# Four-stage graph network forward pass over 6250 nodes and 106250 edges

A Trainium2 kernel in raw Bass, and a series of changes to it. Each change is traced through the code, then its result is given.

The kernel sorts two edge lists into tiles of 128 edges per node block and then makes seven passes over such a list. In each pass GpSimd gathers source rows from `table[p]` by indirect DMA, TensorE multiplies every tile of rows with a one-hot or weighted matrix into PSUM, and VectorE adds the product to the block of `acc` that the number read from `block_of` selects. ScalarE refills the index ring, scales the attention weights and applies the edge activations. Between the passes, node stages update `x_nm`, take statistics, normalise it and write the next table through SyncE. Counting semaphores order the engines inside a stage, and `end_stage` lets all five engines drain and meet between stages.

## The inputs

The reference program's inputs, by name, type and shape:

~~~text
x: float32 [6250, 128]
src: int32 [106250]
dst: int32 [106250]
L0_gnn_lin_w: float32 [128, 128]
L0_gnn_lin_b: float32 [128]
L0_gnn_weight: float32 [3, 128, 128]
L0_gnn_w_ih: float32 [384, 128]
L0_gnn_w_hh: float32 [384, 128]
L0_gnn_b_ih: float32 [384]
L0_gnn_b_hh: float32 [384]
L1_gnn_hyperedge_weight: float32 [6250]
L1_gnn_W: float32 [128, 128]
L1_gnn_b: float32 [128]
L1_gnn_gamma: float32 [128]
L1_gnn_beta: float32 [128]
L2_gnn_kernel: float32 [128, 128]
L2_gnn_kernel1: float32 [128, 128]
L2_gnn_kernel2: float32 [128, 128]
L2_gnn_gamma: float32 [128]
L2_gnn_beta: float32 [128]
L3_gnn_We1: float32 [256, 128]
L3_gnn_be1: float32 [128]
L3_gnn_We2: float32 [128, 128]
L3_gnn_be2: float32 [128]
L3_gnn_Wn1: float32 [256, 128]
L3_gnn_bn1: float32 [128]
L3_gnn_Wn2: float32 [128, 128]
L3_gnn_bn2: float32 [128]
~~~

## The kernel

This version passes the check below. Parts that the changes do not touch are left out, as marked.

~~~python
from contextlib import ExitStack
import concourse.bass as bass
from concourse import mybir
F32 = mybir.dt.float32
I32 = mybir.dt.int32
I16 = mybir.dt.int16
U8 = mybir.dt.uint8
ALU = mybir.AluOpType
ACT = mybir.ActivationFunctionType
AX_X = mybir.AxisListType.X
P = 128
N = 6250
E = 106250
NB = (N + P - 1) // P
NBP = 52
NP = NBP * P
CB = 2
CN = CB * P
NODE_ITERS = NP // (2 * CN)
EC = 832
E_FULL = E // EC
E_REST = E - E_FULL * EC
CH = 8
T = -(-((E + NB * (P - 1)) // P) // (2 * CH)) * 2 * CH
PASS_ITERS = T // (2 * CH)
TP = T + 2 * CH
W = 132
SC = 16
SCATTER_ITERS = EC // (2 * SC)
PAD_NODE = 63 * P
PAD_LOCAL = 255
MASKB = 128
ST = 250
NST = N // ST
EPS = 1e-5
GRU_LAYERS = 3
class Count:
    def __init__(self, sem, base):
        self.sem, self.base = sem, base
def wait(eng, sem, value):
    if isinstance(value, int) and value <= 0:
        return
    if isinstance(sem, Count):
        eng.wait_ge(sem.sem, value + sem.base)
    else:
        eng.wait_ge(sem, value)
def turns(eng, count, body):
    body(0)
    with eng.Fori(1, count) as i:
        body(i)
def gnn(nc, d):
    ctx = ExitStack()
    with ctx:
        def sb(name, shape, dt=F32):
            return ctx.enter_context(nc.sbuf_tensor(name, shape, dt))
        def sem(name):
            return ctx.enter_context(nc.semaphore(name))
        def dram(name, shape, dt=F32):
            return nc.dram_tensor(name, shape, dt, kind="Internal").ap()
# ... lines 60 to 87 left out
        ps = ctx.enter_context(nc.psum_tensor("ps", [P, 8, 512], F32))
# ... lines 89 to 102 left out
        packed = [acc[:, (6 + k) * EC:(7 + k) * EC].bitcast(I32) for k in range(2)]
        mask = big[:, 0:NB * EC // 4].bitcast(U8).rearrange("p (b c) -> p b c", c=EC)
        m0 = NB * EC // 4
        blk_f = big[:, m0:m0 + EC]
        pos = x_fm[:, 0:EC]
# ... lines 108 to 111 left out
        diag = big[:, m0 + EC + 2 * MASKB:m0 + EC + 3 * MASKB]
        tiny = big[:, m0 + EC + 3 * MASKB:m0 + EC + 3 * MASKB + 8]
        tiny_i = big[:, m0 + EC + 3 * MASKB + 8:m0 + EC + 3 * MASKB + 16].bitcast(I32)
        tile_iota = x_fm[:, 4 * EC:4 * EC + T]
        tile_ge = x_fm[:, 4 * EC + T:4 * EC + 2 * T]
        sel_blocks = x_fm[:, 4 * EC + 2 * T:4 * EC + 2 * T + P]
        assert 4 * EC + 2 * T + P <= NP
        trash = stage[:, 16 * P:16 * P + EC - E_REST].bitcast(I32)
        fill = stage[:, 20 * P:20 * P + T].bitcast(I32)
        h0_slots = m0 + EC + 3 * MASKB + 16
        assert h0_slots + 6 * CN <= 2 * NP
        list_in = stage[:, 0:T].bitcast(I32)
        raw_w = stage[:, 0:10 * P].rearrange("p (m f) -> p m f", f=P)
        tr_w = stage[:, 10 * P:16 * P].rearrange("p (m f) -> p m f", f=P)
        edge_list = [dram(f"edge_list{k}", (P * T + EC, 1), I32) for k in range(2)]
        widths = [P, P, P, P + 1, P + 1, P + 3, P]
        table = [dram(f"table{p}", (NP, w)) for p, w in enumerate(widths)]
        degree_row = dram("degree_row", (NP, 1))
        stage_end = sem("stage_end")
        boundary = {}
        def end_stage(eng, nc_eng):
            boundary[eng] = boundary.get(eng, 0) + 1
            nc_eng.drain().then_inc(stage_end, 1)
            eng.wait_ge(stage_end, 5 * boundary[eng])
        row_landed = [sem(f"row_landed{s}") for s in range(2 * CH)]
        rows_opened = sem("rows_opened")
        made = {}
        def S(name):
            if name not in made:
                made[name] = sem(name)
            return made[name]
        NC = 2 * NODE_ITERS
        moves = {"idx_ready": TP // CH, "summed": T, "added": T, "hot_ready": T // CH + 1, "acc_zero": 1,
# ... lines 145 to 147 left out
        def Q(name, p):
            before = p
            if name == "hot_ready":
                before = sum(m != "att" for m in MODES[:p])
            return Count(S(name), moves.get(name, 0) * before)
        LISTS = [0, 0, 0, 0, 1, 1, 0]
        MODES = ["fm", "fm", "fm", "nm", "nm", "att", "edge"]
        def cslice(c):
            return bass.ds(c * CN, CN)
        def bslice(c):
            return bass.ds(c * CB, CB)
        ring_ohT = stage[:, 0:CH * P].rearrange("p (t e) -> p t e", e=P)
        ring_e = stage[:, CH * P:3 * CH * P].rearrange("p (t e) -> p t e", e=P)
        u1_rows = big[:, 0:NP]
        u2_rows = big[:, NP:2 * NP]
        q_nm = big[:, 0:NP]
        def groups(w):
            per = 512 // w
            return [(g, range(g * per, min((g + 1) * per, CH))) for g in range(-(-CH // per))]
        def psum_sum(h, u, w):
            per = 512 // w
            return ps[:, h * -(-CH // per) + u // per, (u % per) * w:(u % per + 1) * w]
        def pass_pool(p, pool):
            idx_ready, summed = Q("idx_ready", p), Q("summed", p)
            def body(i):
                for h in range(2):
                    wait(pool, idx_ready, 2 * i + h + 1)
                    pool.sem_inc(rows_opened, 1)
                    if not isinstance(i, int):
                        wait(pool, summed, 2 * CH * i + CH * h - CH)
                        pool.sem_inc(rows_opened, 1)
                    for u in range(CH):
                        s = h * CH + u
                        nc.gpsimd.indirect_dma_start(
                            rows[:, s, 0:widths[p]], None, table[p][0:N, :],
                            bass.IndirectOffsetOnAxis(idx_ring[:, s:s + 1], 0),
                        ).then_inc(row_landed[s], 16)
            turns(pool, PASS_ITERS, body)
        def pass_act(p, act):
            k, mode = LISTS[p], MODES[p]
            idx_ready, summed = Q("idx_ready", p), Q("summed", p)
            for h in range(2):
                nc.scalar.copy(idx_ring[:, h * CH:(h + 1) * CH],
                               gather_idx[k][:, h * CH:(h + 1) * CH]).then_inc(idx_ready.sem, 1)
            def body(i):
                for h in range(2):
                    c = 2 * i + h
                    if mode == "att":
                        blk = [act.value_load(block_of[k][0:1, bass.ds(CH * c + u, 1)], min_val=0,
                                              max_val=NB - 1) for u in range(CH)]
                        for u in range(CH):
                            s = h * CH + u
                            wait(act, row_landed[s], 16 * (PASS_ITERS * p + i + 1))
                            nc.scalar.activation(onehot[:, s, :], u1_rows[:, bass.ds(blk[u] * P, P)],
                                                 ACT.Copy, scale=rows[:, s, 129:130]
                                                 ).then_inc(Q("scaled", p).sem, 1)
                    if mode == "edge":
                        for g in range(2):
                            wait(act, Q("flipped", p), 2 * c + g + 1)
                            nc.scalar.copy(ring_ohT[:, 4 * g:4 * g + 4, :].rearrange("p t e -> p (t e)"), ps[:, 4 + g, :]
                                           ).then_inc(Q("flip_copied", p).sem, 1)
                        for g in range(2):
                            wait(act, Q("edge_pre", p), 2 * c + g + 1)
                            nc.scalar.activation(ring_e[:, h * CH + 4 * g:h * CH + 4 * g + 4, :]
                                                 .rearrange("p t e -> p (t e)"), ps[:, 6 + g, :], ACT.Relu
                                                 ).then_inc(Q("edge_act", p).sem, 1)
                    wait(act, summed, CH * c + CH)
                    nc.scalar.copy(idx_ring[:, h * CH:(h + 1) * CH],
                                   gather_idx[k][:, bass.ds(CH * (c + 2), CH)]).then_inc(idx_ready.sem, 1)
            turns(act, PASS_ITERS, body)
        def pass_pe(p, pe):
            k, mode = LISTS[p], MODES[p]
            w = P if mode in ("fm", "edge") else P + 1
            hot_ready, summed, added = Q("weighted" if MODES[p] == "att" else "hot_ready", p), Q("summed", p), Q("added", p)
            def body(i):
                for h in range(2):
                    c = 2 * i + h
                    if mode == "edge":
                        blk = [pe.value_load(block_of[k][0:1, bass.ds(CH * c + u, 1)], min_val=0,
                                             max_val=NB - 1) for u in range(CH)]
                        wait(pe, hot_ready, c + 1)
                        for g in range(2):
                            wait(pe, Q("flip_copied", p), 2 * (c - 1) + g + 1)
                            for u in range(4):
                                last = nc.tensor.transpose(ps[:, 4 + g, u * P:(u + 1) * P],
                                                           onehot[:, h * CH + 4 * g + u, :], ident[:, :])
                            last.then_inc(Q("flipped", p).sem, 1)
                        for g in range(2):
                            wait(pe, Q("edge_act", p), 2 * (c - 1) + g + 1)
                            wait(pe, Q("flip_copied", p), 2 * c + g + 1)
                            for u in range(4):
                                s = h * CH + 4 * g + u
                                out = ps[:, 6 + g, u * P:(u + 1) * P]
                                wait(pe, row_landed[s], 16 * (PASS_ITERS * p + i + 1))
                                nc.tensor.matmul(out, ident[:, :], rows[:, s, 0:P], start=True, stop=False,
                                                 skip_group_check=True)
                                last = nc.tensor.matmul(out, ring_ohT[:, 4 * g + u, :],
                                                        q_nm[:, bass.ds(blk[4 * g + u] * P, P)],
                                                        start=False, stop=True, skip_group_check=True)
                            last.then_inc(Q("edge_pre", p).sem, 1)
                    elif mode != "att":
                        wait(pe, hot_ready, c + 1)
                    for g, tiles in groups(w):
                        wait(pe, added, CH * (c - 2) + tiles[-1] + 1)
                        if mode == "edge":
                            wait(pe, Q("edge_act", p), 2 * c + g + 1)
                        for u in tiles:
                            s = h * CH + u
                            if mode == "edge":
                                lhs, rhs = ring_e[:, s, :], onehot[:, s, :]
                            else:
                                wait(pe, row_landed[s], 16 * (PASS_ITERS * p + i + 1))
                                if mode == "fm":
                                    lhs, rhs = rows[:, s, 0:P], onehot[:, s, :]
                                elif mode == "nm":
                                    lhs, rhs = onehot[:, s, :], rows[:, s, 0:w]
                                else:
                                    wait(pe, hot_ready, CH * c + u + 1)
                                    lhs, rhs = ring_e[:, s, :], rows[:, s, 0:w]
                            nc.tensor.matmul(psum_sum(h, u, w), lhs, rhs, start=True, stop=True,
                                             skip_group_check=True).then_inc(summed.sem, 1)
            turns(pe, PASS_ITERS, body)
        def pass_dve(p, dve):
            k, mode = LISTS[p], MODES[p]
            w = P if mode in ("fm", "edge") else P + 1
            stride = P if mode in ("fm", "edge") else W
            hot_ready, summed, added = Q("weighted" if MODES[p] == "att" else "hot_ready", p), Q("summed", p), Q("added", p)
            nc.vector.memset(acc[:, :], 0.0).then_inc(Q("acc_zero", p).sem, 1)
            wait(dve, Q("acc_zero", p), 1)
            def hots(c, h):
                nc.vector.tensor_tensor(
                    onehot[:, h * CH:(h + 1) * CH, :],
                    iota[:, :].unsqueeze(1).to_broadcast([P, CH, P]),
                    local[k][:, bass.ds(CH * c, CH)].unsqueeze(2).to_broadcast([P, CH, P]),
                    ALU.is_equal).then_inc(hot_ready.sem, 1)
            if mode != "att":
                hots(0, 0)
            def body(i):
                for h in range(2):
                    c = 2 * i + h
                    blk = [dve.value_load(block_of[k][0:1, bass.ds(CH * c + u, 1)], min_val=0,
                                          max_val=NB - 1) for u in range(CH)]
                    if mode != "att":
                        hots(c + 1, 1 - h)
                    else:
                        for u in range(CH):
                            s = h * CH + u
                            wait(dve, Q("scaled", p), CH * c + u + 1)
                            nc.vector.scalar_tensor_tensor(
                                ring_e[:, s, :], u2_rows[:, bass.ds(blk[u] * P, P)], rows[:, s, 130:131],
                                onehot[:, s, :], ALU.mult, ALU.max).then_inc(Q("weighed", p).sem, 1)
                        for u in range(CH):
                            s = h * CH + u
                            wait(dve, Q("weighed", p), CH * c + u + 1)
                            nc.vector.scalar_tensor_tensor(
                                ring_e[:, s, :], iota[:, :], local[k][:, bass.ds(CH * c + u, 1)],
                                ring_e[:, s, :], ALU.is_equal, ALU.mult).then_inc(hot_ready.sem, 1)
                    for g, tiles in groups(w):
                        wait(dve, summed, CH * c + tiles[-1] + 1)
                        for u in tiles:
                            dst = acc[:, bass.ds(blk[u] * stride, w)]
                            wait(dve, added, CH * c + u)
                            nc.vector.tensor_tensor(dst, psum_sum(h, u, w), dst, ALU.add).then_inc(added.sem, 1)
            turns(dve, PASS_ITERS, body)
        def tslot(s):
            return ps[:, 4 + s, 0:CN]
        def flip_pe(tag, pe, src, c, s, ready):
            taken, done = (Q("flip_taken_gru", tag), Q("flip_done_gru", tag)) if isinstance(tag, int) else \
# ... lines 316 to 321 left out
        def cut_dve(tag, dve, c, s, slot):
            wait(dve, S("flip_done" + tag), c - 1)
            nc.vector.tensor_copy(slot, x_nm[:, bslice(c), :].rearrange("p b f -> p (b f)")).then_inc(S("cut" + tag), 1)
        class Steps:
            def __init__(self, eng, name, per_chunk, base=0):
                self.eng, self.sem, self.per, self.c, self.n = eng, S(name), per_chunk, 0, 0
                self.base = base
            def chunk(self, c):
                self.c, self.n = c, 0
            def __call__(self, ins):
                self.n += 1
                ins.then_inc(self.sem, 1)
                self.eng.wait_ge(self.sem, self.c * self.per + self.n + self.base)
        chained = []
        def chain(dve):
            if not chained:
                chained.append(Steps(dve, "dve_chain", 0))
            return chained[0]
        def hold(eng):
            eng.sem_inc(S("held"), 1)
        def stats_dve(tag, dve, c, steps):
            hold(dve)
            for b in range(CB):
                nc.vector.bn_stats(st6[:, 0, b, :], x_nm[:, bass.ds(c * CB + b, 1), :]
                                   .rearrange("p b f -> p (b f)")).then_inc(steps.sem, 1)
                steps.n += 1
            dve.wait_ge(steps.sem, steps.c * steps.per + steps.n + steps.base)
            hold(dve)
            for b in range(CB):
                nc.vector.bn_aggr(mv_chunk[:, b, :], st6[:, 0, b, :]).then_inc(steps.sem, 1)
                steps.n += 1
            dve.wait_ge(steps.sem, steps.c * steps.per + steps.n + steps.base)
            nc.vector.tensor_copy(mv[:, bslice(c), :], mv_chunk[:, :, :])
        def norm_dve(tag, dve):
# ... lines 356 to 361 left out
            def body(i):
                for s in range(2 * CB):
                    b = i * 2 * CB + s
                    blk = x_nm[:, bass.ds(b, 1), :].rearrange("p b f -> p (b f)")
                    nc.vector.tensor_scalar(blk, blk, small[:, 2, bass.ds(b, 1)], small[:, 1, bass.ds(b, 1)],
                                            ALU.subtract, ALU.mult).then_inc(S("normed" + tag), 1)
            turns(dve, NODE_ITERS, body)
        def norm_act(tag, act):
            act.wait_ge(S("norm_var" + tag), 1)
            nc.scalar.activation(small[:, 1, :], small[:, 0, :], ACT.Sqrt).then_inc(S("norm_std" + tag), 1)
        def store_norm_sp(tag, sp, dst):
            def body(i):
                sp.wait_ge(S("normed" + tag), (i + 1) * 2 * CB)
                sp.dma_start(dst[bass.ds(i * 2 * CN, 2 * CN), 0:P].rearrange("(b p) f -> p b f", p=P),
                             x_nm[:, bass.ds(i * 2 * CB, 2 * CB), :]).then_inc(S("stored" + tag), 16)
            turns(sp, NODE_ITERS, body)
            sp.wait_ge(S("stored" + tag), 16 * NODE_ITERS)
# ... lines 379 to 387 left out
        def batch_dve(tag, dve, src, gamma, beta, scale, shift):
            one = chain(dve)
            for n in range(NST):
                last = nc.vector.bn_stats(bst[:, n, :], src[:, n * ST:(n + 1) * ST])
            one(last)
            one(nc.vector.bn_aggr(bmv[:, :], bst[:, :, :].rearrange("p n s -> p (n s)")))
            nc.vector.tensor_scalar(bmv[:, 1:2], bmv[:, 1:2], EPS, None, ALU.add).then_inc(S("batch_var" + tag), 1)
            dve.wait_ge(S("batch_std" + tag), 1)
            one(nc.vector.reciprocal(scale, scale))
            one(nc.vector.tensor_tensor(scale, scale, gamma, ALU.mult))
            one(nc.vector.tensor_tensor(shift, bmv[:, 0:1], scale, ALU.mult))
            one(nc.vector.tensor_tensor(shift, beta, shift, ALU.subtract))
        def batch_act(tag, act, scale):
            act.wait_ge(S("batch_var" + tag), 1)
            nc.scalar.activation(scale, bmv[:, 1:2], ACT.Sqrt).then_inc(S("batch_std" + tag), 1)
        LIN_B, B_R, B_Z, B_IN, B_HN, HY_B, HY_G, HY_BE, AT_G, AT_BE, N1_B, SCALE, SHIFT = range(13)
        def col(j):
            return cols[:, j:j + 1]
        def vec(ap):
            return ap.rearrange("(p a) -> p a", a=1)
        def tmp(j, s):
            return big[:, NP + (2 * j + s) * CN:NP + (2 * j + s + 1) * CN]
        def tmp_h0(j, s):
            return big[:, h0_slots + (2 * j + s) * CN:h0_slots + (2 * j + s + 1) * CN]
        def tmp_acc(j, s):
            return acc[:, (2 * j + s) * CN:(2 * j + s + 1) * CN]
        block = ctx.enter_context(nc.Block())
        @block.sync
        def _(sp):
# ... lines 417 to 435 left out
            sp.wait_ge(S("x_zero"), 1)
            sp.dma_start(x_nm[:, 0:NB - 1, :], d["x"][0:(NB - 1) * P, :].rearrange("(b p) f -> p b f", p=P)).then_inc(S("x_in"), 16)
            sp.dma_start(x_nm[0:N - (NB - 1) * P, NB - 1, :], d["x"][(NB - 1) * P:N, :]).then_inc(S("x_in"), 16)
            sp.wait_ge(S("consts"), 1)
            sp.dma_start(table[3][:, P:P + 1].rearrange("(b p) f -> p (b f)", p=P), ones[:, 0:NBP],
# ... lines 441 to 451 left out
            def h0_out(i):
                sp.wait_ge(S("h0_staged"), 2 * i + 2)
                sp.dma_start(table[0][bass.ds(i * 2 * CN, 2 * CN), :].rearrange("(b p) f -> p b f", p=P),
                             stage_rows[:, bass.ds(i * 2 * CB, 2 * CB), :]).then_inc(S("h0_stored"), 16)
# ... lines 456 to 468 left out
                    def rows_out(i, p=p):
                        wait(sp, Q("flip_taken_gru", p), 2 * i + 2)
                        sp.dma_start(table[p + 1][bass.ds(i * 2 * CN, 2 * CN), :].rearrange("(b p) f -> p b f", p=P),
                                     stage_rows[:, bass.ds(i * 2 * CB, 2 * CB), :]).then_inc(Q("stored_gru", p).sem, 16)
# ... lines 473 to 489 left out
            def hyper_out(i):
                sp.wait_ge(S("hyper_scaled"), (i + 1) * 2 * CB)
                sp.dma_start(table[4][bass.ds(i * 2 * CN, 2 * CN), 0:P].rearrange("(b p) f -> p b f", p=P),
                             stage_rows[:, bass.ds(i * 2 * CB, 2 * CB), :]).then_inc(S("hyper_stored"), 16)
            turns(sp, NODE_ITERS, hyper_out)
            sp.wait_ge(S("hyper_stored"), 16 * NODE_ITERS)
            sp.wait_ge(S("degree_out"), 16)
            end_stage(sp, nc.sync)
            end_stage(sp, nc.sync)
            end_stage(sp, nc.sync)
            end_stage(sp, nc.sync)
            end_stage(sp, nc.sync)
            end_stage(sp, nc.sync)
            end_stage(sp, nc.sync)
            sp.wait_ge(S("score_cols"), 1)
            def att_out(i):
                sp.dma_start(table[5][bass.ds(i * 2 * CN, 2 * CN), :].rearrange("(b p) f -> p b f", p=P),
                             stage_nm[:, bass.ds(i * 2 * CB, 2 * CB), 0:P + 3]).then_inc(S("att_stored"), 16)
            turns(sp, NODE_ITERS, att_out)
            sp.wait_ge(S("att_stored"), 16 * NODE_ITERS)
            end_stage(sp, nc.sync)
            end_stage(sp, nc.sync)
            end_stage(sp, nc.sync)
            end_stage(sp, nc.sync)
            def edge_out(i):
                sp.wait_ge(S("p_staged"), 2 * i + 2)
                sp.dma_start(table[6][bass.ds(i * 2 * CN, 2 * CN), :].rearrange("(b p) f -> p b f", p=P),
                             stage_rows[:, bass.ds(i * 2 * CB, 2 * CB), :]).then_inc(S("p_stored"), 16)
            turns(sp, NODE_ITERS, edge_out)
            sp.wait_ge(S("p_stored"), 16 * NODE_ITERS)
            end_stage(sp, nc.sync)
            end_stage(sp, nc.sync)
            sp.dma_start(stage[0:1, 0:NP], degree_row.rearrange("(a n) o -> a (n o)", a=1)).then_inc(S("degree_in"), 16)
            end_stage(sp, nc.sync)
            full = NB - 1
            for n in range(full // (2 * CB)):
                sp.wait_ge(S("normed_ln3"), (n + 1) * 2 * CB)
                sp.dma_start(d["out"][n * 2 * CN:(n + 1) * 2 * CN, :].rearrange("(b p) f -> p b f", p=P),
                             x_nm[:, n * 2 * CB:(n + 1) * 2 * CB, :]).then_inc(S("out_stored"), 16)
            sp.wait_ge(S("normed_ln3"), NB)
            sp.dma_start(d["out"][full * P:N, :], x_nm[0:N - full * P, full, :]).then_inc(S("out_stored"), 16)
            sp.wait_ge(S("out_stored"), 16 * (full // (2 * CB) + 1))
            end_stage(sp, nc.sync)
        @block.gpsimd
        def _(pool):
            step = Steps(pool, "const_steps", 0)
# ... lines 536 to 553 left out
                def body(i, k=k):
                    for h in range(2):
                        pool.wait_ge(S("ring_filled"), 2 * (SCATTER_ITERS * k + i) + h + 1)
                        pool.sem_inc(rows_opened, 1)
                        for u in range(SC):
                            s = h * SC + u
                            nc.gpsimd.indirect_dma_start(
                                edge_list[k], bass.IndirectOffsetOnAxis(idx_ring[:, s:s + 1], 0),
                                val_ring[:, s:s + 1], None).then_inc(S(f"scattered{h}"), 16)
# ... lines 563 to 575 left out
        def _(act):
# ... lines 577 to 579 left out
                def body(i, k=k, first=False):
                    for h in range(2):
                        if not first:
                            act.wait_ge(S(f"scattered{h}"), 16 * SC * (SCATTER_ITERS * k + i))
                        c = 2 * i + h
                        nc.scalar.copy(idx_ring[:, h * SC:(h + 1) * SC], slot_addr[k][:, bass.ds(SC * c, SC)])\
                            .then_inc(S("ring_idx"), 1)
                        act.wait_ge(S("ring_idx"), 2 * SCATTER_ITERS * k + c + 1)
                        nc.scalar.copy(val_ring[:, h * SC:(h + 1) * SC], packed[k][:, bass.ds(SC * c, SC)])\
                            .then_inc(S("ring_filled"), 1)
# ... lines 590 to 648 left out
            def copy_fm(tag):
                def body(i):
                    for s in range(2):
                        c = 2 * i + s
                        act.wait_ge(S("flip_done" + tag), c + 1)
                        nc.scalar.copy(x_fm[:, cslice(c)], tslot(s)).then_inc(S("flip_taken" + tag), 1)
                turns(act, NODE_ITERS, body)
# ... lines 656 to 658 left out
            def scores(i):
                for s in range(2):
                    c = 2 * i + s
                    act.wait_ge(S("s_ready"), c + 1)
                    nc.scalar.activation(u1_rows[:, cslice(c)], ps[:, 2 + s, 0:CN], ACT.Tanh).then_inc(S("act_sc"), 1)
                    nc.scalar.activation(small[:, 4, bslice(c)], ps[:, 2 + s, CN:CN + CB], ACT.Tanh).then_inc(S("act_sc"), 1)
                    nc.scalar.copy(stage_nm[:, bslice(c), 0:P],
                                   tslot(s).rearrange("p (b f) -> p b f", f=P)).then_inc(S("s_taken"), 1)
            turns(act, NODE_ITERS, scores)
            act.wait_ge(S("act_sc"), 4 * NODE_ITERS)
            nc.scalar.activation(u2_rows, u1_rows, ACT.Exp, scale=0.01).then_inc(S("act_exp"), 1)
            nc.scalar.activation(stage_nm[:, :, P + 1], small[:, 4, :], ACT.Exp).then_inc(S("act_exp"), 1)
            nc.scalar.activation(stage_nm[:, :, P + 2], small[:, 4, :], ACT.Exp, scale=0.01).then_inc(S("act_exp"), 1)
            act.wait_ge(S("act_exp"), 3)
            nc.scalar.activation(u1_rows, u1_rows, ACT.Exp).then_inc(S("act_exp"), 1)
# ... lines 674 to 691 left out
            def edge_halves(i):
                for s in range(2):
# ... lines 694 to 696 left out
                    nc.scalar.copy(tmp(1, s), tslot(s)).then_inc(S("flip_taken_x3"), 1)
                    act.wait_ge(S("pq_ready"), c + 1)
                    nc.scalar.copy(stage_rows[:, bslice(c), :],
                                   ps[:, s, :].rearrange("p (b h f) -> p b h f", b=CB, h=2)[:, :, 0, :]
                                   ).then_inc(S("p_staged"), 1)
            turns(act, NODE_ITERS, edge_halves)
            end_stage(act, nc.scalar)
# ... lines 704 to 719 left out
        def _(pe):
            pe.wait_ge(S("consts"), 1)
            for k in range(2):
# ... lines 723 to 729 left out
                for j in range(2):
                    last = nc.tensor.matmul(ps[:, 3 + j, 0:T // 2], sel_blocks,
                                            tile_ge[:, j * (T // 2):(j + 1) * (T // 2)], start=True, stop=True)
                last.then_inc(S("tile_blocks"), 1)
                if k == 0:
                    pe.wait_ge(S("weights_in"), 80)
# ... lines 736 to 762 left out
                def flip_new(c, s, p=p):
                    flip_pe(p, pe, tmp(6, s), c, s, Q("h_ready", p))
# ... lines 765 to 799 left out
            def hyper_rows(i):
                for s in range(2):
                    c = 2 * i + s
                    flip_pe("_hr", pe, tmp(0, s), c, s, S("hy_relu"))
# ... lines 804 to 806 left out
            def to_fm(i):
                for s in range(2):
                    c = 2 * i + s
                    flip_pe("_x2", pe, tmp(0, s), c, s, S("cut_x2"))
            turns(pe, NODE_ITERS, to_fm)
            end_stage(pe, nc.tensor)
            def scores(i):
                for s in range(2):
                    c = 2 * i + s
                    pe.wait_ge(S("xn_ready"), c + 1)
                    for j in range(2):
                        last = nc.tensor.matmul(ps[:, s, j * CN:(j + 1) * CN], w_att[:, (1 + j) * P:(2 + j) * P],
                                                tmp_acc(0, s), start=True, stop=True)
                    last.then_inc(S("sc_ready"), 1)
                    wait(pe, S("s_taken"), c - 1)
                    for b in range(CB):
                        nc.tensor.matmul(ps[:, 4 + s, b * P:(b + 1) * P], tmp_acc(0, s)[:, b * P:(b + 1) * P],
                                         w_att[:, 0:P], start=True, stop=True)
                    pe.wait_ge(S("sc_prod"), c + 1)
                    nc.tensor.matmul(ps[:, 2 + s, 0:CN], ones[:, :], tmp_acc(1, s), start=True, stop=True)
                    for b in range(CB):
                        last = nc.tensor.matmul(ps[:, 2 + s, CN + b:CN + b + 1],
                                                tmp_acc(2, s)[:, b * P:(b + 1) * P], ones[:, 0:1],
                                                start=True, stop=True)
                    last.then_inc(S("s_ready"), 1)
# ... lines 832 to 838 left out
            def edge_halves(i):
                for s in range(2):
                    c = 2 * i + s
                    flip_pe("_x3", pe, tmp(0, s), c, s, S("cut_x3"))
                    pe.wait_ge(S("flip_taken_x3"), c + 1)
                    wait(pe, S("p_staged"), c - 1)
                    wait(pe, S("q_taken"), c - 1)
                    for b in range(CB):
                        last = nc.tensor.matmul(ps[:, s, b * CN:(b + 1) * CN], tmp(1, s)[:, b * P:(b + 1) * P],
                                                w_e1, start=True, stop=True)
                    last.then_inc(S("pq_ready"), 1)
            turns(pe, NODE_ITERS, edge_halves)
            end_stage(pe, nc.tensor)
# ... lines 852 to 854 left out
            def node_mlp(i):
                for s in range(2):
# ... lines 857 to 866 left out
                    pe.wait_ge(S("hid_copied"), c + 1)
                    wait(pe, S("mesh_added"), c - 1)
                    for b in range(CB):
                        nc.tensor.matmul(ps[:, 4 + s, b * P:(b + 1) * P], tmp(1, s)[:, b * P:(b + 1) * P], w_n2,
# ... lines 871 to 878 left out
        def _(dve):
# ... lines 880 to 889 left out
            for k in range(2):
# ... lines 891 to 895 left out
                with dve.Fori(0, NB) as b:
                    nc.vector.tensor_scalar(mask[:, bass.ds(b, 1), :].rearrange("p b c -> p (b c)"), blk_f,
                                            iota[:, bass.ds(b, 1)], None, ALU.is_equal, ALU.add,
                                            accum_out=count_b[:, bass.ds(b, 1)]).then_inc(S("masked"), 1)
                dve.wait_ge(S("masked"), NB * (k + 1))
                dve.sem_inc(S("counted"), 1)
                dve.wait_ge(S("totals"), k + 1)
# ... lines 903 to 910 left out
                step(nc.vector.tensor_copy(base, ps[:, 2, 0:MASKB]))
                dve.wait_ge(S("tile_blocks"), k + 1)
                for j in range(2):
                    nc.vector.tensor_copy(block_of[k][:, j * (T // 2):(j + 1) * (T // 2)], ps[:, 3 + j, 0:T // 2])
                step(nc.vector.memset(pos, 0.0))
                with dve.Fori(0, NB) as b:
                    m = mask[:, bass.ds(b, 1), :].rearrange("p b c -> p (b c)")
                    nc.vector.tensor_tensor_scan(scan[:, 0, :], ones_row, m, base[:, bass.ds(b, 1)],
                                                 ALU.mult, ALU.add).then_inc(S("scanned"), 1)
                    dve.wait_ge(S("scanned"), 3 * (NB * k + b) + 1)
                    nc.vector.tensor_tensor(scan[:, 1, :], scan[:, 0, :], m, ALU.mult).then_inc(S("scanned"), 1)
                    dve.wait_ge(S("scanned"), 3 * (NB * k + b) + 2)
                    nc.vector.tensor_tensor(pos, pos, scan[:, 1, :], ALU.add).then_inc(S("scanned"), 1)
                dve.wait_ge(S("scanned"), 3 * NB * (k + 1))
                step(nc.vector.tensor_scalar(tmp_int, pos, -1.0, None, ALU.add))
                step(nc.vector.tensor_scalar(loc_int, tmp_int, P - 1, None, ALU.bitwise_and))
# ... lines 927 to 972 left out
            for p in range(GRU_LAYERS):
# ... lines 974 to 978 left out
                def residual(c, s, p=p, stat=stat):
                    stat.chunk(c)
                    blk = x_nm[:, bslice(c), :].rearrange("p b f -> p (b f)")
                    wait(dve, Q("flip_done_gru", p), c + 1)
                    nc.vector.tensor_tensor(blk, blk, tslot(s), ALU.add).then_inc(Q("flip_taken_gru", p).sem, 1)
                    wait(dve, Q("flip_taken_gru", p), c + 1)
                    stats_dve("", dve, c, stat)
                def gru(i, p=p, steps=steps, last_layer=last_layer):
                    for s in range(2):
# ... lines 988 to 1001 left out
                        if not last_layer:
                            wait(dve, Q("h_kept", p), c - 1)
                        nc.vector.tensor_tensor(tmp(6, s), tmp(5, s), tmp(3, s), ALU.add).then_inc(Q("h_ready", p).sem, 1)
                turns(dve, NODE_ITERS, gru)
                if last_layer:
# ... lines 1007 to 1014 left out
            def hyper_scale(i):
                for s in range(2 * CB):
                    b = i * 2 * CB + s
                    nc.vector.tensor_scalar(stage_rows[:, bass.ds(b, 1), :].rearrange("p b f -> p (b f)"),
                                            acc_nm[:, bass.ds(b, 1), 0:P].rearrange("p b f -> p (b f)"),
                                            small[:, 1, bass.ds(b, 1)], None, ALU.mult).then_inc(S("hyper_scaled"), 1)
            turns(dve, NODE_ITERS, hyper_scale)
            end_stage(dve, nc.vector)
# ... lines 1023 to 1025 left out
            def node_scale(i):
                for s in range(2):
                    c = 2 * i + s
                    wait(dve, S("flip_done_hy"), c - 1)
                    for b in range(CB):
                        last = nc.vector.tensor_scalar(tmp(0, s)[:, b * P:(b + 1) * P],
                                                       acc_nm[:, bass.ds(c * CB + b, 1), 0:P].rearrange("p b f -> p (b f)"),
                                                       small[:, 1, bass.ds(c * CB + b, 1)], None, ALU.mult)
                    last.then_inc(S("hy_scaled"), 1)
            turns(dve, NODE_ITERS, node_scale)
# ... lines 1036 to 1039 left out
            def hyper_residual(i):
                for s in range(2):
                    c = 2 * i + s
                    stat.chunk(c)
                    blk = x_nm[:, bslice(c), :].rearrange("p b f -> p (b f)")
                    dve.wait_ge(S("flip_done_hr"), c + 1)
                    nc.vector.tensor_tensor(blk, blk, tslot(s), ALU.add).then_inc(S("flip_taken_hr"), 1)
                    dve.wait_ge(S("flip_taken_hr"), c + 1)
                    stats_dve("", dve, c, stat)
            turns(dve, NODE_ITERS, hyper_residual)
            end_stage(dve, nc.vector)
            norm_dve("_ln1", dve)
            end_stage(dve, nc.vector)
            def cut_x2(i):
                for s in range(2):
                    cut_dve("_x2", dve, 2 * i + s, s, tmp(0, s))
            turns(dve, NODE_ITERS, cut_x2)
            dve.wait_ge(S("flip_taken_x2"), 2 * NODE_ITERS)
            batch_dve("_at", dve, x_fm, col(AT_G), col(AT_BE), col(SCALE), col(SHIFT))
            end_stage(dve, nc.vector)
            nc.vector.memset(stage_nm[:, :, P], 1.0)
            def scores(i):
                for s in range(2):
                    c = 2 * i + s
                    wait(dve, S("s_ready"), c - 1)
                    nc.vector.tensor_scalar(tmp_acc(0, s), x_fm[:, cslice(c)], col(SCALE), col(SHIFT), ALU.mult, ALU.add)\
                        .then_inc(S("xn_ready"), 1)
                    dve.wait_ge(S("xn_ready"), c + 1)
                    dve.wait_ge(S("sc_ready"), c + 1)
                    nc.vector.tensor_tensor(tmp_acc(1, s), ps[:, s, 0:CN], tmp_acc(0, s), ALU.mult)
                    nc.vector.tensor_tensor(tmp_acc(2, s), ps[:, s, CN:2 * CN], tmp_acc(0, s), ALU.mult)\
                        .then_inc(S("sc_prod"), 1)
            turns(dve, NODE_ITERS, scores)
            end_stage(dve, nc.vector)
            dve.sem_inc(S("score_cols"), 1)
            end_stage(dve, nc.vector)
            pass_dve(5, dve)
# ... lines 1077 to 1081 left out
            def att_residual(i):
                for s in range(2):
                    c = 2 * i + s
                    stat2.chunk(c)
                    blk = x_nm[:, bslice(c), :].rearrange("p b f -> p (b f)")
                    dve.wait_ge(S("at_relu"), (c + 1) * CB)
                    nc.vector.tensor_tensor(blk, blk, x_fm[:, s * CN:(s + 1) * CN], ALU.add).then_inc(S("at_added"), 1)
                    dve.wait_ge(S("at_added"), c + 1)
                    stats_dve("", dve, c, stat2)
            turns(dve, NODE_ITERS, att_residual)
            end_stage(dve, nc.vector)
            norm_dve("_ln2", dve)
            end_stage(dve, nc.vector)
            def edge_halves(i):
                for s in range(2):
                    c = 2 * i + s
                    cut_dve("_x3", dve, c, s, tmp(0, s))
                    dve.wait_ge(S("flip_taken_x3"), c + 1)
                    nc.vector.tensor_copy(x_fm[:, cslice(c)], tmp(1, s))
                    dve.wait_ge(S("p_staged"), c + 1)
                    nc.vector.tensor_tensor(q_nm[:, cslice(c)].rearrange("p (b f) -> p b f", b=CB),
                                            ps[:, s, :].rearrange("p (b h f) -> p b h f", b=CB, h=2)[:, :, 1, :],
                                            be1_rows.unsqueeze(1).to_broadcast([P, CB, P]), ALU.add)\
                        .then_inc(S("q_taken"), 1)
            turns(dve, NODE_ITERS, edge_halves)
            end_stage(dve, nc.vector)
            pass_dve(6, dve)
            end_stage(dve, nc.vector)
            stat3 = Steps(dve, "mesh_stats", 2 * CB)
            def mesh_residual(i):
                for s in range(2):
                    c = 2 * i + s
                    stat3.chunk(c)
                    blk = x_nm[:, bslice(c), :].rearrange("p b f -> p (b f)")
                    dve.wait_ge(S("mesh_ready"), c + 1)
                    nc.vector.scalar_tensor_tensor(blk, blk, 2.0, ps[:, 4 + s, 0:CN], ALU.mult, ALU.add)\
                        .then_inc(S("mesh_added"), 1)
                    dve.wait_ge(S("mesh_added"), c + 1)
                    stats_dve("", dve, c, stat3)
            turns(dve, NODE_ITERS, mesh_residual)
            end_stage(dve, nc.vector)
            norm_dve("_ln3", dve)
            end_stage(dve, nc.vector)
_INS = ["x", "src", "dst", "L0_gnn_lin_w", "L0_gnn_lin_b", "L0_gnn_weight", "L0_gnn_w_ih", "L0_gnn_w_hh",
        "L0_gnn_b_ih", "L0_gnn_b_hh", "L1_gnn_hyperedge_weight", "L1_gnn_W", "L1_gnn_b", "L1_gnn_gamma",
        "L1_gnn_beta", "L2_gnn_kernel", "L2_gnn_kernel1", "L2_gnn_kernel2", "L2_gnn_gamma", "L2_gnn_beta",
        "L3_gnn_We1", "L3_gnn_be1", "L3_gnn_We2", "L3_gnn_be2", "L3_gnn_Wn1", "L3_gnn_bn1", "L3_gnn_Wn2",
        "L3_gnn_bn2"]
def kernel(**inputs):
    import numpy as np
    import concourse.bacc as bacc
    from concourse.bass_utils import run_bass_kernel_spmd
    nc = bacc.Bacc("TRN2", target_bir_lowering=False, num_devices=1)
    arrays = {name: np.ascontiguousarray(inputs[name]) for name in _INS}
    d = {name: nc.dram_tensor(name, a.shape, mybir.dt.from_np(a.dtype), kind="ExternalInput").ap()
         for name, a in arrays.items()}
    d["out"] = nc.dram_tensor("out", (N, P), F32, kind="ExternalOutput").ap()
    gnn(nc, d)
    return run_bass_kernel_spmd(nc, [arrays], core_ids=[0]).results[0]["out"]
~~~

## The check

Each version is built for the chip and then run in the instruction-level simulator with its race detector on. The run must end, and the outputs must be finite and agree with the reference within bounds. A version can fail by a data race (a PSUM bank conflict among them), a semaphore race, a deadlock, NaN or inf, wrong values, a read of memory that it has not written, or a refusal by the build. The simulator fills memory that was never written with NaN and refuses most reads of bytes that still belong to an earlier tile.

## Change 1, to the kernel above

~~~diff
--- before.py
+++ after.py
@@ -161,6 +161,12 @@
         u1_rows = big[:, 0:NP]
         u2_rows = big[:, NP:2 * NP]
         q_nm = big[:, 0:NP]
+        block_regs = {}
+        def tile_blocks(eng, k, c):
+            if eng not in block_regs:
+                block_regs[eng] = [eng.alloc_register(f"block{u}") for u in range(CH)]
+            eng.load(block_regs[eng], block_of[k][0:1, bass.ds(CH * c, CH)])
+            return [eng.snap(r, min_val=0, max_val=NB - 1) for r in block_regs[eng]]
         def groups(w):
             per = 512 // w
             return [(g, range(g * per, min((g + 1) * per, CH))) for g in range(-(-CH // per))]
@@ -193,8 +199,7 @@
                 for h in range(2):
                     c = 2 * i + h
                     if mode == "att":
-                        blk = [act.value_load(block_of[k][0:1, bass.ds(CH * c + u, 1)], min_val=0,
-                                              max_val=NB - 1) for u in range(CH)]
+                        blk = tile_blocks(act, k, c)
                         for u in range(CH):
                             s = h * CH + u
                             wait(act, row_landed[s], 16 * (PASS_ITERS * p + i + 1))
@@ -1114,8 +1119,7 @@
                     stat3.chunk(c)
                     blk = x_nm[:, bslice(c), :].rearrange("p b f -> p (b f)")
                     dve.wait_ge(S("mesh_ready"), c + 1)
-                    nc.vector.scalar_tensor_tensor(blk, blk, 2.0, ps[:, 4 + s, 0:CN], ALU.mult, ALU.add)\
-                        .then_inc(S("mesh_added"), 1)
+                    nc.vector.tensor_tensor(blk, blk, ps[:, 4 + s, 0:CN], ALU.add).then_inc(S("mesh_added"), 1)
                     dve.wait_ge(S("mesh_added"), c + 1)
                     stats_dve("", dve, c, stat3)
             turns(dve, NODE_ITERS, mesh_residual)
~~~

The change adds a helper, tile_blocks, that loads eight block numbers into kept registers, uses it on ScalarE in the attention pass, and makes mesh_residual add blk to the PSUM result without the factor 2.0. Two things are to be checked: whether each blk[u] in pass_act names its own tile's block until its last use, and whether blk counted once in mesh_residual gives the reference's sum.

In `pass_act` the body calls `tile_blocks(act, k, c)` once per half. `eng.load` brings elements 8c to 8c + 7 of `block_of[k]` into eight registers and `eng.snap` is taken anew after each load, so `blk[u]` is element `CH * c + u`. Only the eight activations of that half use it. Before the next load ScalarE passes `wait(act, summed, CH * c + CH)`. The matmuls that raise `summed` wait for VectorE's weights, and VectorE waits on `Q("scaled", p)`, which those activations raise. The registers are reloaded after their last use has finished, so this place holds.

The kernel above agrees with the reference, and its `mesh_residual` forms 2.0 times `blk` plus `ps[:, 4 + s, 0:CN]`. The new line forms `blk` plus the same PSUM values. `stats_dve` then takes each node's mean and variance, and `norm_dve("_ln3", dve)` subtracts and scales. That removes an offset and a scale per row, but x + m is no scaled or shifted copy of 2x + m: the weight of x against m is halved. SyncE stores these rows to `d["out"]`, so the output values are wrong.

Verdict: it gives wrong values.

Result: the version gave wrong values.

~~~text
output 0 (6250, 128): relative error 3.186e-01 (under 2e-2 is asked for); farthest at (4375, 33): 1.2513984441757202 for 3.064762830734253
~~~

## Change 2, to the kernel above

~~~diff
--- before.py
+++ after.py
@@ -161,6 +161,12 @@
         u1_rows = big[:, 0:NP]
         u2_rows = big[:, NP:2 * NP]
         q_nm = big[:, 0:NP]
+        block_regs = {}
+        def tile_blocks(eng, k, c):
+            if eng not in block_regs:
+                block_regs[eng] = [eng.alloc_register(f"block{u}") for u in range(CH)]
+            eng.load(block_regs[eng], block_of[k][0:1, bass.ds(CH * c, CH)])
+            return [eng.snap(r, min_val=0, max_val=NB - 1) for r in block_regs[eng]]
         def groups(w):
             per = 512 // w
             return [(g, range(g * per, min((g + 1) * per, CH))) for g in range(-(-CH // per))]
@@ -193,8 +199,7 @@
                 for h in range(2):
                     c = 2 * i + h
                     if mode == "att":
-                        blk = [act.value_load(block_of[k][0:1, bass.ds(CH * c + u, 1)], min_val=0,
-                                              max_val=NB - 1) for u in range(CH)]
+                        blk = tile_blocks(act, k, c)
                         for u in range(CH):
                             s = h * CH + u
                             wait(act, row_landed[s], 16 * (PASS_ITERS * p + i + 1))
@@ -223,8 +228,7 @@
                 for h in range(2):
                     c = 2 * i + h
                     if mode == "edge":
-                        blk = [pe.value_load(block_of[k][0:1, bass.ds(CH * c + u, 1)], min_val=0,
-                                             max_val=NB - 1) for u in range(CH)]
+                        blk = tile_blocks(pe, k, c)
                         wait(pe, hot_ready, c + 1)
                         for g in range(2):
                             wait(pe, Q("flip_copied", p), 2 * (c - 1) + g + 1)
@@ -285,8 +289,7 @@
             def body(i):
                 for h in range(2):
                     c = 2 * i + h
-                    blk = [dve.value_load(block_of[k][0:1, bass.ds(CH * c + u, 1)], min_val=0,
-                                          max_val=NB - 1) for u in range(CH)]
+                    blk = tile_blocks(dve, k, c)
                     if mode != "att":
                         hots(c + 1, 1 - h)
                     else:
@@ -1098,7 +1101,7 @@
                     cut_dve("_x3", dve, c, s, tmp(0, s))
                     dve.wait_ge(S("flip_taken_x3"), c + 1)
                     nc.vector.tensor_copy(x_fm[:, cslice(c)], tmp(1, s))
-                    dve.wait_ge(S("p_staged"), c + 1)
+                    dve.wait_ge(S("pq_ready"), c + 1)
                     nc.vector.tensor_tensor(q_nm[:, cslice(c)].rearrange("p (b f) -> p b f", b=CB),
                                             ps[:, s, :].rearrange("p (b h f) -> p b h f", b=CB, h=2)[:, :, 1, :],
                                             be1_rows.unsqueeze(1).to_broadcast([P, CB, P]), ALU.add)\
@@ -1114,8 +1117,7 @@
                     stat3.chunk(c)
                     blk = x_nm[:, bslice(c), :].rearrange("p b f -> p (b f)")
                     dve.wait_ge(S("mesh_ready"), c + 1)
-                    nc.vector.scalar_tensor_tensor(blk, blk, 2.0, ps[:, 4 + s, 0:CN], ALU.mult, ALU.add)\
-                        .then_inc(S("mesh_added"), 1)
+                    nc.vector.tensor_tensor(blk, blk, ps[:, 4 + s, 0:CN], ALU.add).then_inc(S("mesh_added"), 1)
                     dve.wait_ge(S("mesh_added"), c + 1)
                     stats_dve("", dve, c, stat3)
             turns(dve, NODE_ITERS, mesh_residual)
~~~

The change loads block numbers through tile_blocks on three engines, lets VectorE's edge_halves wait on pq_ready instead of p_staged, and drops the factor 2.0 in mesh_residual. Two things are to be checked: whether mesh_residual's x_nm plus ps is the sum the reference normalises, and whether pq_ready alone keeps VectorE's read of ps[:, s, :] safe beside ScalarE's copy from that bank.

`mesh_residual` in the kernel above, which agrees with the reference, weights `blk` by 2.0 before it adds `ps[:, 4 + s, 0:CN]`. The new line weights it by 1, and a normalisation per node cannot restore the ratio of the two terms, so this is a fault in the values. It stands after `pass_dve(6, dve)`, two stages behind `edge_halves`, whose fault is met first.

`ps` is `[P, 8, 512]` in float32, so `ps[:, s, :]` is one 2 KiB bank on all four quadrants. TensorE raises `pq_ready` once per chunk. ScalarE waits for c + 1, copies the halves at index 0 and raises `p_staged`. VectorE waited for `p_staged`, hence for the end of that copy; now it waits for `pq_ready` at c + 1 too. `flip_taken_x3` marks only ScalarE's earlier copy from `tslot(s)`.

At c = 0 one increment releases both engines, and both read bank 0 with nothing between them. The PSUM page of the Trainium skill counts two reads of one bank and quadrant, disjoint columns included, as a collision. This is a data race.

Verdict: it fails with a data race.

Result: the version failed with a data race.

~~~text
PsumBankConflict: PSUM bank conflict (core 0): Activation READ(ps) and the earlier DVE READ(ps) both use PSUM bank 0, partitions 0-31, and nothing orders them: the earlier instruction is DVE instruction #9500 and engine Activation is only synchronized with DVE instructions through #9498. Two engines may not access one 2048-byte PSUM bank within the same 32-partition quadrant at the same time, reads included and whether or not their bytes overlap (here partitions 0-127 on DVE and 0-127 on Activation): the bank is one single-ported RAM per partition and the hardware does not arbitrate. On trn2 the NEFF runs to completion and NRT reports TRAINIUM_NC_ERROR_TYPE_PSUM_COLLISION (NRT_EXEC_COMPLETED_WITH_ERR, code 1004), a colliding read can return corrupted data and a colliding Activation or DVE write is mostly dropped; measured for every pairing of a PE write, an Activation read or write and a DVE read or write in one block, clean across quadrants and across banks. Order the two with a semaphore wait, or put them on different banks. (neuron-cc's scheduler fences such pairs, in a pass concourse does not run; Tile serializes the accesses to each PSUM bank.)
[cut]
~~~

## Change 3, to the kernel above

~~~diff
--- before.py
+++ after.py
@@ -124,7 +124,7 @@
         raw_w = stage[:, 0:10 * P].rearrange("p (m f) -> p m f", f=P)
         tr_w = stage[:, 10 * P:16 * P].rearrange("p (m f) -> p m f", f=P)
         edge_list = [dram(f"edge_list{k}", (P * T + EC, 1), I32) for k in range(2)]
-        widths = [P, P, P, P + 1, P + 1, P + 3, P]
+        widths = [P, P, P, W, W, W, P]
         table = [dram(f"table{p}", (NP, w)) for p, w in enumerate(widths)]
         degree_row = dram("degree_row", (NP, 1))
         stage_end = sem("stage_end")
@@ -504,7 +504,7 @@
             sp.wait_ge(S("score_cols"), 1)
             def att_out(i):
                 sp.dma_start(table[5][bass.ds(i * 2 * CN, 2 * CN), :].rearrange("(b p) f -> p b f", p=P),
-                             stage_nm[:, bass.ds(i * 2 * CB, 2 * CB), 0:P + 3]).then_inc(S("att_stored"), 16)
+                             stage_nm[:, bass.ds(i * 2 * CB, 2 * CB), :]).then_inc(S("att_stored"), 16)
             turns(sp, NODE_ITERS, att_out)
             sp.wait_ge(S("att_stored"), 16 * NODE_ITERS)
             end_stage(sp, nc.sync)
@@ -1058,6 +1058,7 @@
             batch_dve("_at", dve, x_fm, col(AT_G), col(AT_BE), col(SCALE), col(SHIFT))
             end_stage(dve, nc.vector)
             nc.vector.memset(stage_nm[:, :, P], 1.0)
+            nc.vector.memset(stage_nm[:, :, P + 3], 0.0)
             def scores(i):
                 for s in range(2):
                     c = 2 * i + s
@@ -1114,8 +1115,7 @@
                     stat3.chunk(c)
                     blk = x_nm[:, bslice(c), :].rearrange("p b f -> p (b f)")
                     dve.wait_ge(S("mesh_ready"), c + 1)
-                    nc.vector.scalar_tensor_tensor(blk, blk, 2.0, ps[:, 4 + s, 0:CN], ALU.mult, ALU.add)\
-                        .then_inc(S("mesh_added"), 1)
+                    nc.vector.tensor_tensor(blk, blk, ps[:, 4 + s, 0:CN], ALU.add).then_inc(S("mesh_added"), 1)
                     dve.wait_ge(S("mesh_added"), c + 1)
                     stats_dve("", dve, c, stat3)
             turns(dve, NODE_ITERS, mesh_residual)
~~~

The change widens tables 3, 4 and 5 to W columns, stores and zeroes the last column of stage_nm, and drops the factor 2.0 in mesh_residual. Two things are to be checked: whether every column that pass_pool gathers from table[3] and table[4] has been written, and whether blk plus ps[:, 4 + s, 0:CN] is the residual that the reference takes.

`widths` now gives `table[3]` and `table[4]` W = 132 columns, where 129 stood before. `hyper_out` fills columns `0:P` of `table[4]`, `store_norm_sp` fills `0:P` of its `dst`, and one DMA fills `table[3][:, P:P + 1]`. The diff adds no store to either table. The unchanged lines were made for 129 columns: a column slice there ends at 129 or before, and a whole-row store has a source of that width. Columns 129 to 131 therefore keep the simulator's NaN.

With p = 3, `pass_pool` gathers `rows[:, s, 0:widths[p]]` from `table[p][0:N, :]`, so 3 of every 132 elements moved were never written. The first gather of that pass brings NaN in. Mode "nm" multiplies only `rows[:, s, 0:w]` with w = 129, so a chip would not be harmed by this read.

`mesh_residual` drops the 2.0 on `blk` that the kernel above, agreeing with the reference, applies. That second fault would spoil the values on a chip as well, but it runs after pass 6, and the gather of pass 3 comes first.

Verdict: it produces NaN or inf.

Result: the version produced NaN or inf.

~~~text
NonfiniteError: table3 has 384 nan elements, 2.272727272727273% of the runs that the gather moves
~~~

## Change 4, to the kernel above

~~~diff
--- before.py
+++ after.py
@@ -161,6 +161,12 @@
         u1_rows = big[:, 0:NP]
         u2_rows = big[:, NP:2 * NP]
         q_nm = big[:, 0:NP]
+        block_regs = {}
+        def tile_blocks(eng, k, c):
+            if eng not in block_regs:
+                block_regs[eng] = [eng.alloc_register(f"block{u}") for u in range(CH)]
+            eng.load(block_regs[eng], block_of[k][0:1, bass.ds(CH * c, CH)])
+            return [eng.snap(r, min_val=0, max_val=NB - 1) for r in block_regs[eng]]
         def groups(w):
             per = 512 // w
             return [(g, range(g * per, min((g + 1) * per, CH))) for g in range(-(-CH // per))]
@@ -193,8 +199,7 @@
                 for h in range(2):
                     c = 2 * i + h
                     if mode == "att":
-                        blk = [act.value_load(block_of[k][0:1, bass.ds(CH * c + u, 1)], min_val=0,
-                                              max_val=NB - 1) for u in range(CH)]
+                        blk = tile_blocks(act, k, c)
                         for u in range(CH):
                             s = h * CH + u
                             wait(act, row_landed[s], 16 * (PASS_ITERS * p + i + 1))
@@ -223,8 +228,7 @@
                 for h in range(2):
                     c = 2 * i + h
                     if mode == "edge":
-                        blk = [pe.value_load(block_of[k][0:1, bass.ds(CH * c + u, 1)], min_val=0,
-                                             max_val=NB - 1) for u in range(CH)]
+                        blk = tile_blocks(pe, k, c)
                         wait(pe, hot_ready, c + 1)
                         for g in range(2):
                             wait(pe, Q("flip_copied", p), 2 * (c - 1) + g + 1)
@@ -285,8 +289,7 @@
             def body(i):
                 for h in range(2):
                     c = 2 * i + h
-                    blk = [dve.value_load(block_of[k][0:1, bass.ds(CH * c + u, 1)], min_val=0,
-                                          max_val=NB - 1) for u in range(CH)]
+                    blk = tile_blocks(dve, k, c)
                     if mode != "att":
                         hots(c + 1, 1 - h)
                     else:
@@ -1058,6 +1061,7 @@
             batch_dve("_at", dve, x_fm, col(AT_G), col(AT_BE), col(SCALE), col(SHIFT))
             end_stage(dve, nc.vector)
             nc.vector.memset(stage_nm[:, :, P], 1.0)
+            nc.vector.memset(stage_nm[:, :, P + 3], 0.0)
             def scores(i):
                 for s in range(2):
                     c = 2 * i + s
~~~

The change replaces the per-tile value_load calls of three engines by tile_blocks, which reloads eight kept registers per engine, and zeroes column P + 3 of stage_nm. Two things are to be checked: whether every use of blk[u] takes the number loaded for its own c before the registers are reloaded, and whether column P + 3 of stage_nm holds no live data when the memset runs.

`tile_blocks` loads `block_of[k][0:1, bass.ds(CH * c, CH)]`, elements 8c to 8c + 7. T is 880 and c ends at 109, so the last element is 879. The call heads each half, snaps after each load and keeps a separate register list per engine. ScalarE's `u1_rows`, TensorE's `q_nm` and VectorE's `u2_rows` and `dst` use `blk[u]` before the same engine's next call. ScalarE's wait on `summed` and TensorE's wait on `edge_act` let those uses finish before the reload. No wait stands behind VectorE's last `dst`. There the Trainium skill's advanced details page has the sequencer read an instruction and push it into the engine's queue before it reads the next. The kernel above relies on the same order where `Fori` advances `i` right behind ScalarE's copy from `gather_idx[k]`, with no wait between them. The reload stands behind the last use, so every address is formed from its own c.

The memset follows an `end_stage`. In that stage ScalarE writes columns 0 to 127, 129 and 130 of `stage_nm`, and VectorE sets column 128, so a contiguous view of the area could not stay whole through it. Column 131 belongs to none of these writes, and `att_out` reads `0:P + 3`, ending at column 130. `ring_e` and `ring_ohT` are filled by their passes before TensorE reads them, and the `drain()` in `end_stage` finishes the memset before pass 5. No live data is lost and nothing races.

Verdict: it passes the check.

Result: the version passed the check.
